# A change to a kernel

A Trainium2 kernel in raw Bass. Each change is traced through the code before it is run; then its result is given, and at the end why.

## The inputs

From the reference program:

~~~python
kernel_name = 'mk_recurrent_d2_jaxref_r8_dc5f8d'
~~~

The reference program's inputs, by name, type and shape:

~~~text
L0_attn_x: float32 [2, 1024, 128]
L0_attn_WQ: float32 [128, 128]
L0_attn_WK: float32 [128, 128]
L0_attn_WV: float32 [128, 128]
L0_attn_WO: float32 [128, 128]
L0_ffn_gate: float32 [128, 8]
L0_ffn_experts_w1: float32 [8, 128, 512]
L0_ffn_experts_w2: float32 [8, 512, 128]
L0_ffn_experts_w3: float32 [8, 128, 512]
L1_attn_W_omega: float32 [128, 128]
L1_attn_b_omega: float32 [128]
L1_attn_log_scale: float32 [128]
L1_attn_ln_gamma: float32 [512]
L1_attn_ln_beta: float32 [512]
L1_attn_W1: float32 [256, 512]
L1_attn_b1: float32 [256]
L1_attn_W2: float32 [128, 256]
L1_attn_b2: float32 [128]
L1_ffn_router_w: float32 [128, 8]
L1_ffn_w0_kernel: float32 [8, 128, 688]
L1_ffn_w1_kernel: float32 [8, 128, 688]
L1_ffn_wo_kernel: float32 [8, 688, 128]
~~~

## The kernel

This version passes the check below. Parts that the changes do not touch are left out, as marked.

~~~python
from contextlib import ExitStack
import numpy as np
import concourse.bass as bass
from concourse import mybir
ALU = mybir.AluOpType
ACT = mybir.ActivationFunctionType
F32 = mybir.dt.float32
BF16 = mybir.dt.bfloat16
I32 = mybir.dt.int32
AX_X = mybir.AxisListType.X
P = 128
B, S, D = 2, 1024, 128
T = B * S
NT = T // P
H, DK = 16, 8
HG = 4
NG = B * (H // HG)
QT = S // P
E = 8
I0 = 512
NB0 = 2 * T // P + E
XB0, YB0 = 8, 4
# ... lines 23 to 26 left out
HT = 6
HS = [(115 * min(k, 4) + 114 * max(k - 4, 0), 115 if k < 4 else 114) for k in range(HT)]
ROW = D + 2
BIG = 3.0e38
EPS = 1e-5
W_META, ID_META = D, D + 1
SCALE = float(DK) ** -0.5
C_ID, C_UP, C_LT, C_SEL, C_K128, C_BLK, C_SLOT, C_DUMP = 0, 128, 256, 384, 392, 408, 448, 576
C_W = 608
TWO_PI = 2.0 * float(np.pi)
# ... lines 37 to 39 left out
ROUND = 12582912.0
PI_DOWN = 3.1415925
HALF_PI = float(np.float32(np.pi / 2))
def exp_units(kt):
    return HG * (2 * min(kt, QT // 2) + max(kt - QT // 2, 0))
EXP_UNITS = exp_units(QT)
def max_tiles(k, kt):
    if kt < QT // 2:
        return k + 1, ([[7, 0], [6, 1], [5, 2], [4, 3]] if k < 1 else [[7], [4], [5], [2]])[kt]
    return k + 2, ([] if k < 0 else [[0], [6], [3], [1]][kt - QT // 2])
def step_plan(k):
    plan = []
    for kt in range(QT):
# ... lines 53 to 76 left out
def build(nc, x, WQ, WK, WV, WO, gate, w1, w2, w3, WomT, b_om, log_scale, gamma, beta, W1T, b1, W2T, b2,
# ... lines 78 to 80 left out
    qscr = nc.dram_tensor("q_parts", (3, P, T), BF16, kind="Internal").ap()
    kscr = nc.dram_tensor("k_parts", (H, 4, DK, T), BF16, kind="Internal").ap()
    xs = [nc.dram_tensor("slots0", (NB0 * P, ROW), F32, kind="Internal").ap(),
          nc.dram_tensor("slots1", (SLOTS1 + 2 * T, ROW), F32, kind="Internal").ap()]
    ys = [nc.dram_tensor("results0", (2 * T + NB0 * P, D), F32, kind="Internal").ap(),
          nc.dram_tensor("results1", (2 * T + SLOTS1, D), F32, kind="Internal").ap()]
    with ExitStack() as ctx:
        def sb(name, shape, dt=F32):
            return ctx.enter_context(nc.sbuf_tensor(name, shape, dt))
        def sem(name):
            return ctx.enter_context(nc.semaphore(name))
        C = sb("C", [P, C_W])
        ident = C[:, C_ID:C_ID + P]
        bc = sb("bc", [P, 4, P], BF16)
        ident_b, upper_b, before_b, ones_b = (bc[:, i, :] for i in range(4))
        ones_d = sb("ones_d", [P, P])
        ones_f = sb("ones_f", [P, P])
        idt = sb("idt", [P, 2 * NT], I32)
        rows = [sb("rows_a", [P, NT, ROW]), sb("rows_b", [P, NT, ROW])]
        xn = rows[0][:, :, 0:D]
        shared = sb("shared", [P, T])
        xnT = shared[:, :]
        attn = shared[:, :].rearrange("p (n d) -> p n d", d=D)
        stat = sb("stat", [P, NT, 6])
        mv = sb("mv", [P, NT, 2])
        rstd = sb("rstd", [P, 4, NT])
        rt = sb("rt", [P, 12, NT, E])
        rs = sb("rs", [P, 12, NT])
        sel_b = sb("sel_b", [P, 2, NT, E], BF16)
        cmp = sb("cmp", [P, NB0 * E])
        posn = sb("posn", [P, 2, NT], I32)
        blk_f = sb("blk_f", [P, 4, NB0])
        blk_e = sb("blk_e", [P, NB0], I32)
        gate_sb = sb("gate_sb", [P, 2, 32])
        AW, MW = 101 * 256, 66 * 256
        arena = sb("arena", [P, AW + MW])
        def region(at, words, dt=F32):
            a = arena[:, at:at + words]
            return a if dt is F32 else a.bitcast(dt)
        QK = region(0, 12288, BF16).rearrange("p (s j o t) -> p s j o t", s=3, j=HG, o=2)
        Pr = region(12288, 8192).rearrange("p (s j t) -> p s j t", s=2, j=HG)
# ... lines 122 to 124 left out
        V = region(20480, NT * H * 9).rearrange("p (n h d) -> p n h d", n=NT, h=H)
        OT = region(22784, 1024)
        mrow = region(23808, 1024, BF16).rearrange("p (s t) -> p s t", s=2)
        MP = region(24832, 1024, BF16).rearrange("p (s m c) -> p s m c", s=2, m=32)
        x_in = region(AW + 12288, 2048).rearrange("p (n d) -> p n d", d=D)
        wqkv = region(AW + 14336, 512).rearrange("p (w d) -> p w d", w=4)
        mpart = sb("mpart", [P, 32, 2])
        msm = sb("msm", [P, 4, 32])
        rc = sb("rc", [P, 4, HG])
        wo_sb = sb("wo_sb", [P, P])
        A2 = AW
        w1_sb = region(A2, 4096)
        w3_sb = region(A2 + 4096, 4096)
        w2_sb = region(A2 + 8192, 4096)
        o = A2 + 12288
        xb0 = region(o, XB0 * ROW).rearrange("p (s c) -> p s c", s=XB0); o += XB0 * ROW
# ... lines 141 to 146 left out
        attnT = region(0, 2048)
# ... lines 148 to 174 left out
        banks = ctx.enter_context(nc.psum_tensor("banks", [P, 8, 512], F32))
        psE = banks[:, 0:4, :].rearrange("p (s a) c -> p s (a c)", s=2)
        psM = banks[:, 4:6, :]
        psO = banks[:, 6:8, :].rearrange("p a c -> p (a c)")
        ring_e = [banks[:, i, :] for i in range(3)]
        ring_m = [banks[:, 3 + i, :] for i in range(3)]
        names = """sum_ps sum_sb ld_const ld_x ld_proj ld_moe0 ld_posr ld_L1 pads_in xn_ready xT_ps xT_sb proj_ps
            p1_done rem_done v_ps v_sb ld_gate lg_ps lg_sb selb_ready pre_ps pre_sb routed
            m_ready m_free e_ready e_free pv_done o_evac turned mp_ready mrow_ready mrow_in
            aT_ps aT_sb s_ps s_done rows_ready scattered blkpos_ready a_ps a_sb g_ps u_ps
            sg_done hid_done ht_ps ht_done y_ps y_done f_done gated ew_free om_ps om_done
            phi_ready abs_ready trig_done ctx_ready sq_done st_ps wprep cb_ps rb_diag rb_ps
            rb_sb h1_ps h1_pre h1_act h2_ps s1_done out_done dve_chain gates_exp gates_d v_ones
            r_done p2_done k_zero mem_set zero_o x2_done wg_ps wg_done el_done sqrt_in sqrt_out
            y1_done a1_ps a1_sb u1_ps g1_ps hid1_done act1_done gate_zero lt_ps lt_sb"""
        Z = {n: sem(n) for n in names.split()}
        qk_store = [sem(f"qk_store{i}") for i in range(B)]
        slot_in = [sem(f"slot_in{i}") for i in range(3)]
        xb_in = [sem(f"xb_in{i}") for i in range(XB0)]
        yb_out = [sem(f"yb_out{i}") for i in range(YB0)]
# ... lines 195 to 200 left out
        def chain(eng, name):
            count = [0]
            def link(ins):
                count[0] += 1
                ins.then_inc(Z[name], 1)
                eng.wait_ge(Z[name], count[0])
            return link
        def over_tiles(a):
            return a.unsqueeze(1).to_broadcast([P, NT, E])
        def over_experts(a):
            return a.unsqueeze(2).to_broadcast([P, NT, E])
        @block.sync
        def _(sp):
            sp.dma_start(x_in, x_t).then_inc(Z["ld_x"], 16)
            sp.dma_start(C[:, :], consts).then_inc(Z["ld_const"], 16)
            sp.dma_start(idt[:, :], ids).then_inc(Z["ld_const"], 16)
            sp.dma_start(wqkv[:, 0, :], WQ).then_inc(Z["ld_proj"], 16)
            sp.dma_start(wqkv[:, 1, :], WK).then_inc(Z["ld_proj"], 16)
            sp.dma_start(wqkv[:, 2, :], WV).then_inc(Z["ld_proj"], 16)
            sp.dma_start(wo_sb[:, :], WO).then_inc(Z["ld_proj"], 16)
            sp.wait_ge(Z["gate_zero"], 1)
            sp.dma_start(gate_sb[:, 0, 0:E], gate).then_inc(Z["ld_gate"], 16)
            sp.dma_start(gate_sb[:, 1, 0:E], router).then_inc(Z["ld_gate"], 16)
            def store_parts(b):
                cols = slice(b * S, (b + 1) * S)
                sp.wait_ge(Z["rem_done"], 4 * (b + 1))
                sp.wait_ge(Z["k_zero"], 1)
                sp.dma_start(qscr.rearrange("g p t -> p g t")[:, :, cols], parts_q[:, :, cols]).then_inc(qk_store[b], 16)
                for g in range(4):
                    sp.dma_start(bass.AP(kscr.tensor, g * DK * T + b * S, [[4 * DK * T, H], [T, DK], [1, S]]),
                                 parts_k[:, g, cols]).then_inc(qk_store[b], 16)
            def load_group(g):
# ... lines 233 to 236 left out
                if g >= 3:
                    sp.wait_ge(Z["e_ready"], EXP_UNITS * (g - 2))
                for j in range(HG):
                    h = HG * hq + j
                    for q in range(3):
                        sp.dma_start(QK[32 * q:32 * q + 32, slot, j, 0, :],
                                     bass.AP(qscr.tensor, q * P * T + h * DK * T + b * S,
                                             [[0, 4], [T, DK], [1, S]])).then_inc(slot_in[slot], 16)
                    sp.dma_start(QK[0:96, slot, j, 1, :],
                                 bass.AP(kscr.tensor, h * 4 * DK * T + b * S,
                                         [[0, 3], [T, 4 * DK], [1, S]])).then_inc(slot_in[slot], 16)
            store_parts(0)
            load_group(0)
            store_parts(1)
            sp.dma_start(xs[0], pad_rows).then_inc(Z["pads_in"], 16)
            load_group(1)
            load_group(2)
            for g in range(NG):
                sp.wait_ge(Z["mrow_ready"], 2 * (g + 1))
                for j in range(HG):
                    sp.dma_start(QK[96:99, g % 3, j, 0, :], mrow[32 * j:32 * j + 3, g % 2, :]).then_inc(Z["mrow_in"], 16)
                if 3 <= g + 2 < NG:
                    load_group(g + 2)
# ... lines 260 to 280 left out
            def load_block(c, j):
                sp.dma_start(xb0[:, c, :], xs[0][bass.ds(j * P, P), :]).then_inc(xb_in[c], 16)
# ... lines 283 to 294 left out
            def load_expert(s, e):
                first = bass.ds(e, 1)
                for w, k in enumerate((w0k, w1k)):
                    sp.dma_start(ew[s][w], k[first, :, :].rearrange("e m h -> m (e h)")).then_inc(w_in[s], 16)
                sp.dma_start(ew[s][2][0:115, 0:4, :],
                             wok[first, 0:460, :].rearrange("e (k p) m -> p (e k) m", p=115)).then_inc(w_in[s], 16)
                sp.dma_start(ew[s][2][0:114, 4:6, :],
                             wok[first, 460:H1, :].rearrange("e (k p) m -> p (e k) m", p=114)).then_inc(w_in[s], 16)
            def load_slots(s, e):
                sp.dma_start(xb1[:, s, :, :],
                             xs[1][bass.ds(e * 4 * P, 4 * P), :].rearrange("(m p) c -> p m c", p=P)).then_inc(e1_in[s], 16)
            load_expert(0, 0)
            load_expert(1, 1)
            sp.wait_ge(Z["scattered"], 16 * 4 * NT)
            load_slots(0, 0)
            load_slots(1, 1)
# ... lines 311 to 322 left out
            for c in range(4):
                sp.wait_ge(Z["x2_done"], c + 1)
                sp.dma_start(out_t[:, 4 * c:4 * c + 4, :], x1[:, 4 * c:4 * c + 4, :]).then_inc(Z["out_done"], 16)
            sp.wait_ge(Z["out_done"], 64)
        @block.gpsimd
        def _(pool):
            pool.memset(parts_k[:, 3, :], 0.0).then_inc(Z["k_zero"], 1)
            pool.memset(V, 1.0).then_inc(Z["v_ones"], 1)
            pool.memset(mpart[:, :, :], -BIG).then_inc(Z["mem_set"], 1)
            pool.memset(MP, 0.0).then_inc(Z["mem_set"], 1)
            for s in range(3):
                pool.wait_ge(Z["mem_set"], 2 + s)
                pool.memset(QK[96:99, s, :, 1, :], 1.0).then_inc(Z["mem_set"], 1)
            def scatter_rows(l):
                for a in range(2):
                    if l == 1:
                        pool.wait_ge(Z["routed"], 2 + a)
                    for n in range(NT):
                        pool.indirect_dma_start(xs[l], bass.IndirectOffsetOnAxis(ap=posn[:, a, n:n + 1], axis=0),
                                                rows[a][:, n, :], None).then_inc(Z["scattered"], 16)
            pool.wait_ge(Z["pads_in"], 48)
            pool.wait_ge(Z["routed"], 1)
            pool.wait_ge(Z["rows_ready"], 1)
            scatter_rows(0)
            def scatter_results(c, j):
                pool.wait_ge(Z["y_done"], j + 1)
                pool.nop(nofuse=True)
                pool.indirect_dma_start(ys[0], bass.IndirectOffsetOnAxis(ap=yb0[:, c, ID_META:ROW].bitcast(I32), axis=0),
                                        yb0[:, c, 0:D], None).then_inc(yb_out[c], 16)
            with pool.Fori(0, NB0 // YB0) as i:
                for c in range(YB0):
                    scatter_results(c, YB0 * i + c)
            pool.wait_ge(Z["rows_ready"], 2)
            scatter_rows(1)
            with pool.Fori(0, E // 2) as i:
                for s in range(2):
                    pool.wait_ge(Z["y1_done"], 2 * i + s + 1)
                    pool.nop(nofuse=True)
                    for m in range(4):
                        pool.indirect_dma_start(
                            ys[1], bass.IndirectOffsetOnAxis(ap=yb1[:, s, m, ID_META:ROW].bitcast(I32), axis=0),
                            yb1[:, s, m, 0:D], None).then_inc(y1_out[s], 16)
        @block.scalar
        def _(act):
            def sqrt_of(times):
                act.wait_ge(Z["sqrt_in"], times)
                act.activation(rstd[:, 1, :], rstd[:, 0, :], ACT.Sqrt).then_inc(Z["sqrt_out"], 1)
            sqrt_of(1)
            act.wait_ge(Z["v_ones"], 1)
            def across_copy(c):
                act.wait_ge(Z["xT_ps"], c + 1)
                act.copy(xnT[:, 512 * c:512 * c + 512], psM[:, 0, :]).then_inc(Z["xT_sb"], 1)
            across_copy(0)
            for c in range(4):
                cols = slice(512 * c, 512 * c + 512)
                for v in (2 * c, 2 * c + 1):
                    part = (parts_q, parts_k)[v % 2]
                    act.wait_ge(Z["proj_ps"], v + 1)
                    act.copy(part[:, 0, cols], psE[:, v % 2, 0:512]).then_inc(Z["p1_done"], 1)
                if c < 3:
                    across_copy(c + 1)
                for v in (2 * c, 2 * c + 1):
                    part = (parts_q, parts_k)[v % 2]
                    act.wait_ge(Z["r_done"], v + 1)
                    act.copy(part[:, 1, cols], rem[:, v % 2, :]).then_inc(Z["p2_done"], 1)
                act.wait_ge(Z["v_ps"], c + 1)
                act.copy(V[:, 4 * c:4 * c + 4, :, 0:DK],
                         psM[:, 1, :].rearrange("p (n h d) -> p n h d", n=4, h=H)).then_inc(Z["v_sb"], 1)
            act.wait_ge(Z["xn_ready"], 1)
            act.copy(rows[1][:, :, 0:D], xn).then_inc(Z["rows_ready"], 1)
            act.wait_ge(qk_store[0], 80)
            act.wait_ge(qk_store[1], 80)
# ... lines 395 to 421 left out
            def x_copy(c, j):
                act.wait_ge(Z["a_ps"], j + 1)
                if not isinstance(j, int) or j >= 2:
                    act.wait_ge(Z["u_ps"], j - 1)
                act.copy(xT0[:, c % 2, :], psO[:, 0:P]).then_inc(Z["a_sb"], 1)
            def silu(c, j):
                act.wait_ge(Z["g_ps"], j + 1)
                if not isinstance(j, int) or j >= 2:
                    act.wait_ge(Z["hid_done"], j - 1)
                act.activation(sg0[:, c % 2, :], psE[:, c % 2, 0:512], ACT.Silu).then_inc(Z["sg_done"], 1)
            def h_copy(c, j):
                act.wait_ge(Z["ht_ps"], j + 1)
                if not isinstance(j, int) or j >= 2:
                    act.wait_ge(Z["y_ps"], j - 1)
                act.copy(hT0[:, c % 2, :], psM[:, c % 2, :]).then_inc(Z["ht_done"], 1)
# ... lines 437 to 450 left out
            def gate_half(times, c):
                act.wait_ge(Z["f_done"], 2 * times + c + 1)
                act.activation(ya[:, 8 * c:8 * c + 8, :], ya[:, 8 * c:8 * c + 8, :], ACT.Silu).then_inc(Z["gated"], 1)
# ... lines 454 to 472 left out
            def x_copy1(s, e):
                act.wait_ge(Z["a1_ps"], e + 1)
                if not isinstance(e, int) or e >= 2:
                    act.wait_ge(Z["u1_ps"], HT * (e - 1))
                act.copy(xT1[:, s, :], psM[:, 0, :]).then_inc(Z["a1_sb"], 1)
            def gelu1(e, k):
                act.wait_ge(Z["g1_ps"], HT * e + k + 1)
                if not isinstance(e, int) or HT * e + k >= 2:
                    act.wait_ge(Z["hid1_done"], HT * e + k - 1)
                act.activation(act1[0:HS[k][1], k % 2, :], psE[0:HS[k][1], k % 2, 0:512],
                               ACT.Gelu_apprx_tanh).then_inc(Z["act1_done"], 1)
# ... lines 484 to 519 left out
        def _(dve):
            link = chain(dve, "dve_chain")
            def layer_norm(src, times):
                for n in range(NT):
                    ins = dve.bn_stats(stat[:, n, :], src[:, n, :])
                link(ins)
                for n in range(NT):
                    ins = dve.bn_aggr(mv[:, n, :], stat[:, n, :])
                link(ins)
                root(mv[:, :, 1], times)
                for n in range(NT):
                    ins = dve.tensor_scalar(xn[:, n, :], src[:, n, :], mv[:, n, 0:1], rstd[:, 2, n:n + 1],
                                            ALU.subtract, ALU.mult)
                ins.then_inc(Z["xn_ready"], 1)
            def root(var, times):
                dve.tensor_scalar(rstd[:, 0, :], var, EPS, None, ALU.add).then_inc(Z["sqrt_in"], 1)
                dve.wait_ge(Z["sqrt_out"], times)
                link(dve.reciprocal(rstd[:, 2, :], rstd[:, 1, :]))
                link(dve.tensor_tensor(rstd[:, 3, :], rstd[:, 2, :], rstd[:, 2, :], ALU.mult))
                link(dve.tensor_tensor(rstd[:, 3, :], rstd[:, 3, :], rstd[:, 0, :], ALU.mult))
                link(dve.tensor_scalar(rstd[:, 3, :], rstd[:, 3, :], -0.5, 1.5, ALU.mult, ALU.add))
                link(dve.tensor_tensor(rstd[:, 2, :], rstd[:, 2, :], rstd[:, 3, :], ALU.mult))
            def first_max(values, best, onehot, t1, t2):
                link(dve.tensor_reduce(best, values, AX_X, ALU.max))
                link(dve.tensor_tensor(t1, values, over_experts(best), ALU.is_equal))
                link(dve.tensor_tensor(t1, t1, over_tiles(C[:, C_SEL:C_SEL + E]), ALU.mult))
                link(dve.tensor_reduce(t2, t1, AX_X, ALU.max))
                link(dve.tensor_tensor(onehot, t1, over_experts(t2), ALU.is_equal))
            def picked(dst, onehot, values, t):
                link(dve.tensor_tensor(t, onehot, values, ALU.mult))
                link(dve.tensor_reduce(dst, t, AX_X, ALU.add))
            R = [rt[:, i, :, :] for i in range(12)]
            r_ = [rs[:, i, :] for i in range(12)]
            tileS = [C[:, C_DUMP:C_DUMP + NT], C[:, C_DUMP + NT:C_DUMP + 2 * NT]]
            dve.memset(gate_sb[:, :, :], 0.0).then_inc(Z["gate_zero"], 1)
            dve.memset(ones_d[:, :], 1.0 / 512.0)
            link(dve.memset(ones_f[:, :], 1.0))
            dve.wait_ge(Z["ld_const"], 32)
            dve.tensor_copy(ident_b, ident)
            dve.tensor_copy(upper_b, C[:, C_UP:C_UP + P])
            dve.tensor_copy(before_b, C[:, C_LT:C_LT + P])
            link(dve.memset(ones_b, 1.0))
            dve.wait_ge(Z["ld_x"], 16)
            layer_norm(x_in, 1)
            for c in range(4):
                cols = slice(512 * c, 512 * c + 512)
                for v in (2 * c, 2 * c + 1):
                    part = (parts_q, parts_k)[v % 2]
                    dve.wait_ge(Z["p1_done"], v + 1)
                    if v >= 2:
                        dve.wait_ge(Z["p2_done"], v - 1)
                        dve.wait_ge(Z["rem_done"], v - 1)
                    dve.tensor_tensor(rem[:, v % 2, :], psE[:, v % 2, 0:512], part[:, 0, cols],
                                      ALU.subtract).then_inc(Z["r_done"], 1)
                for v in (2 * c, 2 * c + 1):
                    part = (parts_q, parts_k)[v % 2]
                    dve.wait_ge(Z["p2_done"], v + 1)
                    dve.wait_ge(Z["r_done"], v + 1)
                    dve.tensor_tensor(part[:, 2, cols], rem[:, v % 2, :], part[:, 1, cols],
                                      ALU.subtract).then_inc(Z["rem_done"], 1)
            dve.wait_ge(Z["lg_ps"], 1)
            dve.tensor_copy(rt[:, 0, :, :], psO[:, 0:NT * E].rearrange("p (n e) -> p n e", e=E)).then_inc(Z["lg_sb"], 1)
            dve.wait_ge(Z["lg_sb"], 1)
            dve.memset(psO[:, :], 0.0).then_inc(Z["zero_o"], 1)
            def route0(part):
                if part == 0:
                    first_max(R[0], r_[0], R[2], R[4], r_[4])
                elif part == 1:
                    link(dve.scalar_tensor_tensor(R[1], R[2], -BIG, R[0], ALU.mult, ALU.add))
                    first_max(R[1], r_[1], R[3], R[4], r_[4])
                    dve.tensor_tensor(sel_b[:, 0, :, :], R[2], R[3], ALU.add).then_inc(Z["selb_ready"], 1)
                    dve.tensor_tensor(r_[2], r_[1], r_[0], ALU.subtract).then_inc(Z["gates_d"], 1)
                elif part == 2:
                    dve.wait_ge(Z["gates_exp"], 1)
                    link(dve.tensor_scalar(r_[4], r_[3], 1.0, None, ALU.add))
                    link(dve.reciprocal(r_[5], r_[4]))
                    dve.tensor_copy(rows[0][:, :, W_META], r_[5])
                    dve.tensor_tensor(rows[1][:, :, W_META], r_[3], r_[5], ALU.mult)
                    for a in range(2):
                        dve.tensor_copy(rows[a][:, :, ID_META:ROW].bitcast(I32),
                                        idt[:, NT * a:NT * a + NT].unsqueeze(2))
                elif part == 3:
                    for e in range(E):
                        ins = dve.tensor_tensor_scan(R[7][:, :, e], ones_f[:, 0:NT], R[6][:, :, e], 0.0, ALU.mult, ALU.add)
                    link(ins)
                    link(dve.tensor_tensor(R[5], R[5], R[7], ALU.add))
                    link(dve.tensor_tensor(R[5], R[5], R[6], ALU.subtract))
                    c8 = cmp[:, 0:E * 16].rearrange("p (e k) -> p e k", e=E)
                    link(dve.tensor_tensor(c8, R[7][:, NT - 1, :].unsqueeze(2).to_broadcast([P, E, 16]),
                                           C[:, C_K128:C_K128 + 16].unsqueeze(1).to_broadcast([P, E, 16]), ALU.is_gt))
                    link(dve.tensor_reduce(blk_f[:, 0, 0:E], c8, AX_X, ALU.add))
                    link(dve.tensor_tensor_scan(blk_f[:, 1, 0:E], ones_f[:, 0:E], blk_f[:, 0, 0:E], 0.0, ALU.mult, ALU.add))
                    link(dve.tensor_tensor(blk_f[:, 2, 0:E], blk_f[:, 1, 0:E], blk_f[:, 0, 0:E], ALU.subtract))
                    link(dve.tensor_scalar(blk_f[:, 2, 0:E], blk_f[:, 2, 0:E], float(P), None, ALU.mult))
                    link(dve.tensor_tensor(R[5], R[5], over_tiles(blk_f[:, 2, 0:E]), ALU.add))
                elif part == 4:
                    picked(r_[6], R[2], R[5], R[8])
                    picked(r_[7], R[3], R[5], R[8])
                    dve.tensor_copy(posn[:, 0, :], r_[6])
                    dve.tensor_copy(posn[:, 1, :], r_[7]).then_inc(Z["routed"], 1)
                else:
                    c40 = cmp[:, :].rearrange("p (j e) -> p j e", e=E)
                    link(dve.tensor_tensor(c40, C[:, C_BLK:C_BLK + NB0].unsqueeze(2).to_broadcast([P, NB0, E]),
                                           blk_f[:, 1, 0:E].unsqueeze(1).to_broadcast([P, NB0, E]), ALU.is_ge))
                    link(dve.tensor_reduce(blk_f[:, 3, :], c40, AX_X, ALU.add))
                    dve.tensor_scalar(blk_e[:, :], blk_f[:, 3, :], float(E - 1), None, ALU.min).then_inc(Z["blkpos_ready"], 1)
            unit = 0
            dve.wait_ge(Z["mem_set"], 5)
            def unit_ready():
                dve.wait_ge(Z["m_ready"], unit + 1)
                return ring_m[unit % 3]
            for k in range(-1, NG + 1):
                for step in step_plan(k):
                    if step[0] == "p1":
                        _, g, j, i, half = step
                        n = min(512, (i + 1) * P - 512 * half)
                        ps = unit_ready()
                        dve.tensor_reduce(mpart[:, j * QT + i, half:half + 1], ps[:, 0:n], AX_X,
                                          ALU.max).then_inc(Z["m_free"], 1)
                        unit += 1
                    elif step[0] == "route":
                        route0(step[1])
                    elif step[0] == "counts":
                        ps = unit_ready()
                        dve.tensor_copy(R[5], ps[:, 0:128].rearrange("p (n e) -> p n e", e=E))
                        dve.tensor_copy(R[6], ps[:, 256:384].rearrange("p (n e) -> p n e", e=E)).then_inc(Z["pre_sb"], 1)
                        dve.wait_ge(Z["pre_sb"], 1)
                        dve.sem_inc(Z["m_free"], 1)
                        unit += 1
                    elif step[0] == "negmax":
                        g = step[1]
                        mp = MP[:, g % 2, :, :]
                        dve.wait_ge(Z["m_free"], unit)
                        link(dve.tensor_reduce(msm[:, 0, :], mpart[:, :, :], AX_X, ALU.max))
                        link(dve.tensor_scalar(mp[:, :, 0], msm[:, 0, :], -1.0, None, ALU.mult))
# ... lines 655 to 657 left out
                    elif step[0] == "maxrow":
                        _, g, half = step
                        ps = unit_ready()
                        if g >= 2:
                            dve.wait_ge(Z["mrow_in"], 64 * (g - 1))
                        dve.tensor_copy(mrow[:, g % 2, 512 * half:512 * half + 512], ps).then_inc(Z["mrow_ready"], 1)
                        dve.wait_ge(Z["mrow_ready"], 2 * g + half + 1)
                        dve.sem_inc(Z["m_free"], 1)
                        unit += 1
                    elif step[0] == "turn":
                        _, g, half = step
                        b, hq = divmod(g, H // HG)
                        ps = unit_ready().rearrange("p (n j c) -> p n j c", n=4, j=HG)
                        dve.wait_ge(Z["m_free"], unit)
                        link(dve.reciprocal(rc[:, :, :], ps[:, :, :, DK]))
                        n0 = QT * b + 4 * half
# ... lines 674 to 677 left out
            def hidden(c, j):
                dve.wait_ge(Z["sg_done"], j + 1)
                dve.wait_ge(Z["u_ps"], j + 1)
                if not isinstance(j, int) or j >= 2:
                    dve.wait_ge(Z["ht_ps"], j - 1)
                dve.tensor_tensor(hid0[:, c % 2, :], psE[:, c % 2, 512:1024], sg0[:, c % 2, :],
                                  ALU.mult).then_inc(Z["hid_done"], 1)
            def result(c, j, uses):
                dve.wait_ge(Z["y_ps"], j + 1)
                if not isinstance(uses, int) or uses:
                    dve.wait_ge(yb_out[c % YB0], 16 * uses)
                xb, yb = xb0[:, c % XB0, :], yb0[:, c % YB0, :]
                dve.tensor_scalar(yb[:, 0:D], psO[:, 512:512 + D], xb[:, W_META:ID_META], None, ALU.mult)
                dve.tensor_copy(yb[:, ID_META:ROW].bitcast(I32), xb[:, ID_META:ROW].bitcast(I32)).then_inc(Z["y_done"], 1)
# ... lines 692 to 704 left out
            def combine(sem_, value, c):
                tiles = slice(8 * c, 8 * c + 8)
                dve.wait_ge(sem_, value)
                dve.tensor_tensor(ya[:, tiles, :], ya[:, tiles, :], yb[:, tiles, :], ALU.add).then_inc(Z["f_done"], 1)
            def finish(layer, c):
                tiles = slice(4 * c, 4 * c + 4)
                dve.wait_ge(Z["gated"], 2 * layer + c // 2 + 1)
                link(dve.tensor_tensor(ya[:, tiles, :], ya[:, tiles, :], s_sb[:, tiles, :], ALU.mult))
                return dve.tensor_tensor(x1[:, tiles, :], x1[:, tiles, :], ya[:, tiles, :], ALU.add)
# ... lines 714 to 754 left out
            def pair(a):
                return a.rearrange("p (g i) e -> p g i e", i=2)
# ... lines 757 to 774 left out
                dve.tensor_tensor(rows[a][:, :, W_META], r_[a], r_[5], ALU.mult).then_inc(Z["routed"], 1)
# ... lines 776 to 794 left out
            def turned_tokens():
                dve.wait_ge(Z["trig_done"], 1)
                dve.tensor_tensor(ctxT[:, 0, :], xnT, cosT, ALU.mult)
                link(dve.tensor_tensor(ctxT[:, 1, :], xnT, sinT, ALU.mult))
            def summed(c, t):
                for b in range(B):
                    cols = slice(S * b, S * b + S)
                    ins = dve.tensor_tensor_scan(t[:, cols], ones_f[:, 0:1].to_broadcast([P, S]), ctxT[:, c, cols], 0.0, ALU.mult, ALU.add)
                link(ins)
                tv = t.rearrange("p (b t) -> p b t", b=B)
                link(dve.tensor_tensor(tv, tv, rpos.unsqueeze(1).to_broadcast([P, B, S]), ALU.mult))
            def by_cosine():
                dve.tensor_tensor(ctxT[:, 2, :], tmpA, cosT, ALU.mult)
                link(dve.tensor_tensor(ctxT[:, 3, :], tmpB, cosT, ALU.mult))
            def by_sine_a():
                link(dve.tensor_tensor(tmpA, tmpA, sinT, ALU.mult))
            def by_sine_b():
                link(dve.tensor_tensor(tmpB, tmpB, sinT, ALU.mult))
            def returned_a():
                dve.tensor_tensor(ctxT[:, 2, :], ctxT[:, 2, :], tmpB, ALU.add).then_inc(Z["ctx_ready"], 1)
            def returned_b():
                dve.tensor_tensor(ctxT[:, 3, :], ctxT[:, 3, :], tmpA, ALU.subtract).then_inc(Z["ctx_ready"], 1)
            def context_norm():
                dve.wait_ge(Z["st_ps"], 1)
                for a in range(2):
                    ins = dve.tensor_copy(r_[a].rearrange("p (c n) -> p c n", c=4),
                                          psO[:, 512 * a:512 * a + 512].rearrange("p (n c r) -> p c n r", n=4, c=4)[:, :, :, 0])
                link(ins)
                link(dve.tensor_tensor(r_[2], r_[0], r_[0], ALU.mult))
                link(dve.tensor_tensor(r_[3], r_[1], r_[2], ALU.subtract))
                root(r_[3], 3)
                for n in range(NT):
                    ins = dve.tensor_scalar(sinT[:, P * n:P * n + P], ident, rstd[:, 2, n:n + 1], None, ALU.mult)
                ins.then_inc(Z["rb_diag"], 1)
            def hidden1(s, e, k):
                dve.wait_ge(Z["act1_done"], HT * e + k + 1)
                dve.wait_ge(Z["u1_ps"], HT * e + k + 1)
                if not isinstance(e, int) or e >= 2:
                    dve.wait_ge(Z["ew_free"], e - 1)
                dve.tensor_tensor(hT1[0:HS[k][1], s, k, :], psE[0:HS[k][1], k % 2, 512:1024], act1[0:HS[k][1], k % 2, :],
                                  ALU.mult).then_inc(Z["hid1_done"], 1)
            def result1(s, e, uses):
                dve.wait_ge(Z["ew_free"], e + 1)
                if not isinstance(uses, int) or uses:
                    dve.wait_ge(y1_out[s], 64 * uses)
                for m in range(4):
                    dve.tensor_scalar(yb1[:, s, m, 0:D], psM[:, 1, P * m:P * m + P], xb1[:, s, m, W_META:ID_META], None, ALU.mult)
                dve.tensor_copy(yb1[:, s, :, ID_META:ROW].bitcast(I32), xb1[:, s, :, ID_META:ROW].bitcast(I32)).then_inc(Z["y1_done"], 1)
# ... lines 843 to 873 left out
            def scaled(u):
                c, o = divmod(u, 2)
                cols = slice(512 * c, 512 * c + 512)
                dve.wait_ge(Z["h1_ps"], u + 1)
                dve.wait_ge(Z["rb_sb"], c + 1)
                dve.tensor_tensor(h1g[:, o, cols], psE[:, u % 2, 0:512], cosT[:, cols], ALU.mult).then_inc(Z["h1_pre"], 1)
            def attended(c):
                dve.wait_ge(Z["h2_ps"], c + 1)
                tiles = slice(4 * c, 4 * c + 4)
                dve.tensor_tensor(s_sb[:, tiles, :], psM[:, c % 2, :].rearrange("p (n d) -> p n d", d=D),
                                  s_sb[:, tiles, :], ALU.add).then_inc(Z["s1_done"], 1)
                dve.wait_ge(Z["s1_done"], c + 1)
# ... lines 886 to 898 left out
        def _(pe):
            def across(n, dst):
                return pe.transpose(dst, xn[:, n, :], ident)
# ... lines 902 to 904 left out
            def across_chunk(c):
                for n in range(4):
                    ins = across(4 * c + n, psM[:, 0, P * n:P * n + P])
                ins.then_inc(Z["xT_ps"], 1)
            across_chunk(0)
            for c in range(4):
# ... lines 911 to 923 left out
                ins.then_inc(Z["v_ps"], 1)
            def logits(ps):
                for n in range(NT):
                    ins = pe.matmul(ps[:, E * n:E * n + E], xnT[:, P * n:P * n + P], gate_sb[:, 0, 0:E], start=True, stop=True)
                ins.then_inc(Z["lg_ps"], 1)
            def counts(l, n, ps):
                pe.wait_ge(Z["selb_ready"], l + 1)
                chosen = sel_b[:, 0:n // 128, :, :].rearrange("p a n e -> p (a n e)")
                pe.matmul(ps[:, 0:n], before_b, chosen, start=True, stop=True)
                pe.matmul(ps[:, 256:256 + n], ones_b, chosen, start=True, stop=True).then_inc(Z["pre_ps"], 1)
            pe.wait_ge(Z["ld_gate"], 32)
            logits(psO[:, 0:512])
            pe.wait_ge(Z["v_sb"], 4)
            pe.wait_ge(Z["rem_done"], 8)
            pe.wait_ge(Z["mem_set"], 5)
            unit = 0
            e = 0
            loaded = -1
            def unit_free():
                if unit >= 3:
                    pe.wait_ge(Z["m_free"], unit - 2)
                return ring_m[unit % 3]
            for k in range(-1, NG + 1):
                if 0 <= k < NG:
                    pe.wait_ge(Z["mrow_in"], 64 * (k + 1))
                for step in step_plan(k):
                    if step[0] == "exp":
                        _, kt, j, half = step
                        q, slot = P * kt + 512 * half, k % 3
                        n = min(512, S - q)
                        if e >= 3:
                            pe.wait_ge(Z["e_free"], e - 2)
                        ins = pe.matmul(ring_e[e % 3][:, 0:n], QK[0:99, slot, j, 1, P * kt:P * kt + P],
                                        QK[0:99, slot, j, 0, q:q + n], start=True, stop=half > 0)
                        if half == 0:
                            ins = pe.matmul(ring_e[e % 3][:, 0:P], upper_b, ident_b, start=False, stop=True)
                        ins.then_inc(Z["e_ready"], 1)
                        e += 1
                    elif step[0] == "p1":
                        _, g, j, i, half = step
                        slot = g % 3
                        if g > loaded:
                            pe.wait_ge(slot_in[slot], 256 * (g // 3 + 1))
                            loaded = g
                        n = min(512, (i + 1) * P - 512 * half)
                        diag = i // 4 == half
                        ps = unit_free()
                        ins = pe.matmul(ps[:, 0:n], QK[0:96, slot, j, 0, P * i:P * i + P],
                                        QK[0:96, slot, j, 1, 512 * half:512 * half + n], start=True, stop=not diag)
                        if diag:
                            ins = pe.matmul(ps[:, n - P:n], ident_b, upper_b, start=False, stop=True)
                        ins.then_inc(Z["m_ready"], 1)
                        unit += 1
                    elif step[0] == "counts":
                        ps = unit_free()
                        counts(0, 128, ps)
                        pe.wait_ge(Z["pre_ps"], 1)
                        pe.sem_inc(Z["m_ready"], 1)
# ... lines 982 to 991 left out
                        unit += 1
                    elif step[0] == "pv":
                        _, g, kt = step
                        b, hq = divmod(g, H // HG)
                        r = QT * g + kt
                        pe.wait_ge(Z["e_free"], EXP_UNITS * g + exp_units(kt + 1))
                        if kt == 0 and g > 0:
                            pe.wait_ge(Z["o_evac"], g)
                        elif kt == 0:
                            pe.wait_ge(Z["zero_o"], 1)
                        for half in range(kt // 4, 2):
                            q0, q1 = max(P * kt, 512 * half), 512 * half + 512
                            for j in range(HG):
# ... lines 1005 to 1008 left out
                    elif step[0] == "turn":
# ... lines 1010 to 1015 left out
                        ins.then_inc(Z["turned"], 1)
                        pe.wait_ge(Z["turned"], 2 * g + half + 1)
                        pe.sem_inc(Z["m_ready"], 1)
                        unit += 1
            pe.wait_ge(Z["m_free"], unit)
            for c in range(4):
                if c >= 2:
# ... lines 1023 to 1026 left out
            for c in range(4):
                pe.wait_ge(Z["aT_sb"], max(c + 1, min(4, c + 3)))
                if c >= 2:
                    pe.wait_ge(Z["s_done"], c - 1)
                for n in range(4):
                    q = P * (4 * c + n)
                    ins = pe.matmul(psM[:, c % 2, P * n:P * n + P], attnT[:, q:q + P], wo_sb[:, :], start=True, stop=True)
                ins.then_inc(Z["s_ps"], 1)
            def turn_in(c, j, uses):
                pe.wait_ge(xb_in[c % XB0], 16 * uses)
                if not isinstance(j, int) or j >= 1:
                    pe.wait_ge(Z["a_sb"], j)
                pe.transpose(psO[:, 0:P], xb0[:, c % XB0, 0:D], ident).then_inc(Z["a_ps"], 1)
            expert = [pe.alloc_register(f"expert{c}") for c in range(4)]
            def read_expert(c, j):
                pe.reg_load(expert[c % 4], blk_e[0:1, bass.ds(j, 1)])
            def up(c, j, last=False):
                e = pe.snap(expert[c % 4], min_val=0, max_val=E - 1)
                pe.wait_ge(Z["a_sb"], j + 1)
                if not isinstance(j, int) or j >= 2:
                    pe.wait_ge(Z["sg_done"], j - 1)
                pe.matmul(psE[:, c % 2, 0:512], xT0[:, c % 2, :], w1_sb[:, bass.ds(e * 512, 512)], start=True, stop=True).then_inc(Z["g_ps"], 1)
                if not isinstance(j, int) or j >= 2:
                    pe.wait_ge(Z["hid_done"], j - 1)
                pe.matmul(psE[:, c % 2, 512:1024], xT0[:, c % 2, :], w3_sb[:, bass.ds(e * 512, 512)], start=True, stop=True).then_inc(Z["u_ps"], 1)
                if not last:
                    read_expert(c + 1, j + 1)
            def turn_hidden(c, j):
                pe.wait_ge(Z["hid_done"], j + 1)
                if not isinstance(j, int) or j >= 2:
                    pe.wait_ge(Z["ht_done"], j - 1)
                for k in range(4):
                    ins = pe.transpose(psM[:, c % 2, P * k:P * k + P], hid0[:, c % 2, P * k:P * k + P], ident)
                ins.then_inc(Z["ht_ps"], 1)
            def down(c, j):
                e = pe.snap(expert[c % 4], min_val=0, max_val=E - 1)
                pe.wait_ge(Z["ht_done"], j + 1)
                if not isinstance(j, int) or j >= 1:
                    pe.wait_ge(Z["y_done"], j)
                for k in range(4):
                    ins = pe.matmul(psO[:, 512:512 + D], hT0[:, c % 2, P * k:P * k + P],
                                    w2_sb[:, bass.ds(e * 512 + k * P, P)], start=(k == 0), stop=(k == 3))
                ins.then_inc(Z["y_ps"], 1)
# ... lines 1070 to 1131 left out
            def turn_in1(s, e, uses):
                pe.wait_ge(e1_in[s], 16 * uses)
                if not isinstance(e, int) or e >= 1:
                    pe.wait_ge(Z["a1_sb"], e)
                for m in range(4):
                    ins = pe.transpose(psM[:, 0, P * m:P * m + P], xb1[:, s, m, 0:D], ident)
                ins.then_inc(Z["a1_ps"], 1)
            def up1(s, e, k, uses):
                h0, hn = HS[k]
                if k == 0:
                    pe.wait_ge(w_in[s], 64 * uses)
                    pe.wait_ge(Z["a1_sb"], e + 1)
                if not isinstance(e, int) or HT * e + k >= 2:
                    pe.wait_ge(Z["act1_done"], HT * e + k - 1)
                pe.matmul(psE[0:hn, k % 2, 0:512], ew[s][0][:, h0:h0 + hn], xT1[:, s, :], start=True, stop=True).then_inc(Z["g1_ps"], 1)
                if not isinstance(e, int) or HT * e + k >= 2:
                    pe.wait_ge(Z["hid1_done"], HT * e + k - 1)
                pe.matmul(psE[0:hn, k % 2, 512:1024], ew[s][1][:, h0:h0 + hn], xT1[:, s, :], start=True, stop=True).then_inc(Z["u1_ps"], 1)
            def down1(s, e):
                pe.wait_ge(Z["hid1_done"], HT * (e + 1))
                if not isinstance(e, int) or e >= 1:
                    pe.wait_ge(Z["y1_done"], e)
                for m in range(4):
                    for k in range(HT):
                        hn = HS[k][1]
                        ins = pe.matmul(psM[:, 1, P * m:P * m + P], hT1[0:hn, s, k, P * m:P * m + P], ew[s][2][0:hn, k, :],
                                        start=(k == 0), stop=(k == HT - 1))
                ins.then_inc(Z["ew_free"], 1)
# ... lines 1160 to 1202 left out
            def layer_1(u):
                c, o = divmod(u, 2)
                if u >= 2:
                    pe.wait_ge(Z["h1_pre"], u - 1)
                for f in range(4):
                    ins = pe.matmul(psE[:, u % 2, 0:512], W1g[:, f, P * o:P * o + P], ctxT[:, f, 512 * c:512 * c + 512],
                                    start=(f == 0), stop=(f == 3))
                ins.then_inc(Z["h1_ps"], 1)
            def layer_2(c):
                pe.wait_ge(Z["h1_act"], 2 * c + 2)
                if c >= 2:
                    pe.wait_ge(Z["s1_done"], c - 1)
                for n in range(4):
                    q = P * (4 * c + n)
                    for o in range(2):
                        ins = pe.matmul(psM[:, c % 2, P * n:P * n + P], h1g[:, o, q:q + P], W2T_sb[:, o, :], start=(o == 0), stop=(o == 1))
                ins.then_inc(Z["h2_ps"], 1)
# ... lines 1220 to 1226 left out
_INS = ["L0_attn_x", "L0_attn_WQ", "L0_attn_WK", "L0_attn_WV", "L0_attn_WO", "L0_ffn_gate", "L0_ffn_experts_w1",
# ... lines 1228 to 1230 left out
_TURNED = {"L1_attn_W_omega", "L1_attn_W1", "L1_attn_W2"}
# ... lines 1232 to 1241 left out
    slot = np.arange(E)[None, :] * G1 * C1 + (n[:, None] * G1 // NT) * C1
# ... lines 1243 to 1251 left out
def kernel(**inputs):
# ... lines 1253 to 1258 left out
    def give(name, a):
        a = _np.ascontiguousarray(a)
        arrays[f"in_{name}_dram"] = a
        args[name] = nc.dram_tensor(f"in_{name}_dram", a.shape, _mybir.dt.from_np(a.dtype), kind="ExternalInput").ap()
# ... lines 1263 to 1267 left out
    out = nc.dram_tensor("out_0_dram", (B, S, D), _mybir.dt.float32, kind="ExternalOutput").ap()
# ... lines 1269 to 1274 left out
~~~

## The check

Each version is built for the chip and then run in the instruction-level simulator with its race detector on. The run must end, and the outputs must be finite and agree with the reference within bounds. A version can fail by a data race, a semaphore race, a deadlock, NaN or inf, wrong values, a read of memory that it has not written, or a refusal by the build. The simulator fills memory that was never written with NaN and refuses most reads of bytes that still belong to an earlier tile.

## Change 1, to the kernel above

~~~diff
--- before.py
+++ after.py
@@ -104,8 +104,8 @@
         stat = sb("stat", [P, NT, 6])
         mv = sb("mv", [P, NT, 2])
         rstd = sb("rstd", [P, 4, NT])
-        rt = sb("rt", [P, 12, NT, E])
-        rs = sb("rs", [P, 12, NT])
+        rt = sb("rt", [P, 11, NT, E])
+        rs = sb("rs", [P, 8, NT])
         sel_b = sb("sel_b", [P, 2, NT, E], BF16)
         cmp = sb("cmp", [P, NB0 * E])
         posn = sb("posn", [P, 2, NT], I32)
@@ -128,10 +128,12 @@
         MP = region(24832, 1024, BF16).rearrange("p (s m c) -> p s m c", s=2, m=32)
         x_in = region(AW + 12288, 2048).rearrange("p (n d) -> p n d", d=D)
         wqkv = region(AW + 14336, 512).rearrange("p (w d) -> p w d", w=4)
+        masked = region(AW + 14848, 768, BF16).rearrange("p (s c) -> p s c", s=3)
+        tail_mask = region(AW + 15616, 512)
         mpart = sb("mpart", [P, 32, 2])
         msm = sb("msm", [P, 4, 32])
         rc = sb("rc", [P, 4, HG])
-        wo_sb = sb("wo_sb", [P, P])
+        wo_sb = region(AW + 16160, P)
         A2 = AW
         w1_sb = region(A2, 4096)
         w3_sb = region(A2 + 4096, 4096)
@@ -217,7 +219,7 @@
             sp.dma_start(wqkv[:, 0, :], WQ).then_inc(Z["ld_proj"], 16)
             sp.dma_start(wqkv[:, 1, :], WK).then_inc(Z["ld_proj"], 16)
             sp.dma_start(wqkv[:, 2, :], WV).then_inc(Z["ld_proj"], 16)
-            sp.dma_start(wo_sb[:, :], WO).then_inc(Z["ld_proj"], 16)
+            sp.dma_start(wo_sb, WO).then_inc(Z["ld_proj"], 16)
             sp.wait_ge(Z["gate_zero"], 1)
             sp.dma_start(gate_sb[:, 0, 0:E], gate).then_inc(Z["ld_gate"], 16)
             sp.dma_start(gate_sb[:, 1, 0:E], router).then_inc(Z["ld_gate"], 16)
@@ -548,8 +550,8 @@
             def picked(dst, onehot, values, t):
                 link(dve.tensor_tensor(t, onehot, values, ALU.mult))
                 link(dve.tensor_reduce(dst, t, AX_X, ALU.add))
-            R = [rt[:, i, :, :] for i in range(12)]
-            r_ = [rs[:, i, :] for i in range(12)]
+            R = [rt[:, i, :, :] for i in range(11)]
+            r_ = [rs[:, i, :] for i in range(8)]
             tileS = [C[:, C_DUMP:C_DUMP + NT], C[:, C_DUMP + NT:C_DUMP + 2 * NT]]
             dve.memset(gate_sb[:, :, :], 0.0).then_inc(Z["gate_zero"], 1)
             dve.memset(ones_d[:, :], 1.0 / 512.0)
@@ -557,6 +559,8 @@
             dve.wait_ge(Z["ld_const"], 32)
             dve.tensor_copy(ident_b, ident)
             dve.tensor_copy(upper_b, C[:, C_UP:C_UP + P])
+            dve.memset(tail_mask[:, 0:512 - P], 0.0)
+            dve.tensor_copy(tail_mask[:, 512 - P:512], C[:, C_UP:C_UP + P])
             dve.tensor_copy(before_b, C[:, C_LT:C_LT + P])
             link(dve.memset(ones_b, 1.0))
             dve.wait_ge(Z["ld_x"], 16)
@@ -634,8 +638,13 @@
                         _, g, j, i, half = step
                         n = min(512, (i + 1) * P - 512 * half)
                         ps = unit_ready()
-                        dve.tensor_reduce(mpart[:, j * QT + i, half:half + 1], ps[:, 0:n], AX_X,
-                                          ALU.max).then_inc(Z["m_free"], 1)
+                        part = mpart[:, j * QT + i, half:half + 1]
+                        if i // 4 == half:
+                            ins = dve.tensor_tensor_reduce(masked[:, unit % 3, 0:n], ps[:, 0:n], tail_mask[:, 512 - n:512], 1.0, -BIG,
+                                                           ALU.add, ALU.max, part)
+                        else:
+                            ins = dve.tensor_reduce(part, ps[:, 0:n], AX_X, ALU.max)
+                        ins.then_inc(Z["m_free"], 1)
                         unit += 1
                     elif step[0] == "route":
                         route0(step[1])
@@ -966,12 +975,9 @@
                             pe.wait_ge(slot_in[slot], 256 * (g // 3 + 1))
                             loaded = g
                         n = min(512, (i + 1) * P - 512 * half)
-                        diag = i // 4 == half
                         ps = unit_free()
                         ins = pe.matmul(ps[:, 0:n], QK[0:96, slot, j, 0, P * i:P * i + P],
-                                        QK[0:96, slot, j, 1, 512 * half:512 * half + n], start=True, stop=not diag)
-                        if diag:
-                            ins = pe.matmul(ps[:, n - P:n], ident_b, upper_b, start=False, stop=True)
+                                        QK[0:96, slot, j, 1, 512 * half:512 * half + n], start=True, stop=True)
                         ins.then_inc(Z["m_ready"], 1)
                         unit += 1
                     elif step[0] == "counts":
@@ -1030,7 +1036,7 @@
                     pe.wait_ge(Z["s_done"], c - 1)
                 for n in range(4):
                     q = P * (4 * c + n)
-                    ins = pe.matmul(psM[:, c % 2, P * n:P * n + P], attnT[:, q:q + P], wo_sb[:, :], start=True, stop=True)
+                    ins = pe.matmul(psM[:, c % 2, P * n:P * n + P], attnT[:, q:q + P], wo_sb, start=True, stop=True)
                 ins.then_inc(Z["s_ps"], 1)
             def turn_in(c, j, uses):
                 pe.wait_ge(xb_in[c % XB0], 16 * uses)
~~~

### Trace

1. The hunks, in the diff's order.
 - `rt` shrinks from 12 to 11 planes of [NT, E], and `rs` from 12 to 8 planes of [NT].
 - `masked` is new: arena AW+14848, 768 words, bf16, three slots of 512. `tail_mask` is new: AW+15616, 512 fp32 words. `wo_sb` becomes `region(AW + 16160, P)` in place of its own tensor.
 - The WO load and the WO matmul operand use the new view without a second index.
 - The lists `R` and `r_` get 11 and 8 entries.
 - DVE fills `tail_mask` with a memset and a copy of C_UP.
 - DVE "p1": a diagonal unit uses `tensor_tensor_reduce` with the mask; other units keep `tensor_reduce`. Semaphore `m_free`, ring banks 3 to 5.
 - PE "p1": the second matmul that added the mask is gone. The first now has `stop=True` and carries the `m_ready` increment.

2. Bounds of the new regions. AW = 25856 and MW = 16896. `masked` covers AW+14848 to 15616: 768 words are 1536 bf16, which is 3 x 512, so the rearrange divides. `tail_mask` covers 15616 to 16128, and `wo_sb` covers 16160 to 16288, below 16896. `x_in` is 12288 to 14336 and `wqkv` is 14336 to 14848. None of these overlap. Total SBUF falls, since `rt`, `rs` and the old `wo_sb` give space back and the arena keeps its size.

3. Do other tenants of the arena touch these words while they are live? `rem`, `parts_q` and `parts_k` are defined in left-out lines. Their uses give sizes: 3 x 2048 bf16 = 3072 words, 4 x 2048 bf16 = 4096, and 2 x 512 fp32 = 1024. The sum is 8192, exactly the size of `Pr`. ACT waits `qk_store[0]` and `qk_store[1]` at 80 after its projection copies, which is the wait such an alias with `Pr` would need. That is consistent with all three lying at 12288 to 20480, but the definitions are not printed, so it stays a likelihood.

4. The layer 0 expert buffers. `w1_sb`, `w3_sb` and `w2_sb` end at AW+12288. `xb0` takes 8 x 130 = 1040 words and ends at AW+13328. These are DMA targets and stay below 14848. The buffers in the left-out lines (`yb0` 520, `xT0` 256, then 1024-word ones) may reach `masked` and `tail_mask`. Could they be written too early? `xT0` is written after `a_ps`, `sg0` after `g_ps`, `hid0` after `sg_done` and `u_ps`, and `hT0` after `ht_ps`. All of those come from PE instructions, or for `sg_done` from ACT behind `g_ps`, after `pe.wait_ge(Z["m_free"], unit)`, by which point every masked reduction has finished. The WO matmuls also precede them on PE, whose matmuls complete in program order. These possible overlaps close.

5. `wo_sb` life. SP writes it at the start under `ld_proj`, and PE reads it in the `s_ps` loop after attention. The printed loads do not reach AW+16160 before then. Lines 260 to 280 are left out, so an early load there cannot be excluded. The operand is [P, 128] as before, so `attnT` times `wo_sb` keeps its shape.

6. `tail_mask` written before read. `dve.wait_ge(Z["ld_const"], 32)` covers both loads on that semaphore (C and `idt`, 16 each), so C_UP has landed. The memset writes columns 0 to 384 and the copy writes 384 to 512, which is disjoint and complete. Is the later read a bare same-engine read-after-write? The following `link(dve.memset(ones_b, 1.0))` increments `dve_chain` on completion and waits for it. The VectorE queue is strict FIFO by the Trainium skill, and many later links and waits precede the first "p1". The read is ordered.

7. Mask position. A diagonal unit has `i // 4 == half`. For i=0, half=0: n=128 and `tail_mask[:, 384:512]` is the upper block alone. For i=3, half=0: n=512, the whole row, zeros in 0 to 384 and the block in the last 128. For i=4, half=1: n = 640-512 = 128. For i=7, half=1: n=512. The removed matmul wrote `ps[:, n - P:n]` with identity transposed times `upper_b`, that is, upper[q, k] added at the last 128 columns. The new addition lands in the same place with the same orientation. For i=5, half=0: not diagonal, n = min(512, 768) = 512, plain reduction as before.

8. Values. The fp32 C_UP replaces its bf16 copy, so hidden columns get nearly the same offset. The maximum is a softmax shift: the exp matmul still adds `upper_b` itself and reads the shift through `mrow`. A small rounding of the maximum would cancel between numerator and denominator. The start value -BIG is finite, and bf16 has the fp32 exponent range, so the scratch output does not overflow from a finite mask near that size. Each row keeps its own diagonal key unmasked, so the maximum is a real score.

9. Legality of the new instruction. in0 is PSUM fp32 and in1 is SBUF fp32, so only one tensor input is in PSUM, as the Trainium skill requires of VectorE. The output is bf16 in SBUF, so the PSUM word-write rule does not apply. The accumulator output is an fp32 [P, 1] slice of `mpart`. All start at partition 0. The argument order (scale, initial value, two operators, accumulator) cannot be checked from the printed lines. The bf16 output is only scratch and the reduction is a max into fp32, so a low-precision accumulation refusal has little ground, yet it is not excluded.

10. Slot reuse of `masked`. Unit 1 and unit 4 share slot 1, at the same distance as unit 0 and unit 3, which are not diagonal. Is a write by the later unit ordered after one by the earlier? For unit 3, PE runs `pe.wait_ge(Z["m_free"], unit - 2)`, so m_free >= 1, which is unit 0's completion. Only then does PE issue the matmul that makes `m_ready` reach 4, for which DVE waits. In the middle, unit 40 needs m_free >= 38, the completion of unit 37, which has the same residue. The last trip follows the same rule. Units of kind counts, maxrow and turn also increment `m_free` once, counts and maxrow after their completion wait. The write-after-write closes through the ring of three.

11. `mpart` consumption. Before "negmax" DVE runs `dve.wait_ge(Z["m_free"], unit)`, so all accumulator results are present. The Trainium skill describes an accumulator op as a main instruction plus an accumulator read; the increment on the call must follow that read, which is the builder's matter. Column half=1 for i<4 keeps the -BIG from Pool, behind `mem_set` 5.

12. PE side. With the second matmul gone, a unit has one matmul with `start=True, stop=True`, and `m_ready` fires at its completion. One increment per unit remains. No bank is shared by PE and DVE at one time, because `unit_free` guards each bank. `upper_b` and `ident_b` are still used by "exp".

13. Shrunk lists. The printed uses reach R[8] and r_[7]. `context_norm` uses r_[0] to r_[3]. Lines 714 to 754 and 757 to 774 may use R[9] or R[10], which exist. An R[11] or r_[8] there would raise an index error at build; no printed line does so.

14. Weighing. No printed line yields a certain fault. The riskiest new access is the repeated write of `masked[:, unit % 3]`, closed by `pe.wait_ge(Z["m_free"], unit - 2)` together with `m_ready`. The remaining risks, in order, are a build refusal over the new instruction or an index in left-out lines, then an arena tenant in left-out lines overlapping `wo_sb` or the mask. The forecast is a pass.

Verdict before the run: it passes the check (chance of passing: 80 in 100).

### Result

The version passed the check. It also gave the right result on a Trainium2 chip.

## Why change 1 passed

A near version failed with a data race:

~~~text
RaceCondition: Single-core race (core 0)
WRITE(masked) without proper synchronization with prior op WRITE(masked) which is DVE instruction #82, but this WRITE is only synchronized with DVE instructions through #79.
Prior Instruction I-2574 : DVE TENSOR_TENSOR_REDUCE_ADD_MAX wait:S[m_ready]>=2 out=[dt.bfloat16@masked_set:[[512, 128], [1, 512]], dt.float32@mpart_set+15:[[64, 128], [1, 1]]] in=[dt.float32@banks_set+2048:[[4096, 128], [1, 512]], dt.float32@tail_mask_set:[[512, 128], [1, 512]], -300000000000000000000000000000000000000, 1] isa_opcode=174 verify=True op_name=TENSOR_TENSOR_REDUCE_ADD_MAX rd1_en=True subdim=0 shape=CustomDveShape.TTSS imm2=0.0 row=1 perf_max=0 stateful=False 
[cut]
~~~

From that version to this one (the hunks that bear on the fault; 7 others are left out):

~~~diff
--- before.py
+++ after.py
@@ -113,7 +113,5 @@
         blk_e = sb("blk_e", [P, NB0], I32)
         gate_sb = sb("gate_sb", [P, 2, 32])
-        tail_mask = sb("tail_mask", [P, 512])
-        masked = sb("masked", [P, 512], BF16)
-        AW, MW = 101 * 256, 64 * 256
+        AW, MW = 101 * 256, 66 * 256
         arena = sb("arena", [P, AW + MW])
         def region(at, words, dt=F32):
@@ -131,4 +129,6 @@
         x_in = region(AW + 12288, 2048).rearrange("p (n d) -> p n d", d=D)
         wqkv = region(AW + 14336, 512).rearrange("p (w d) -> p w d", w=4)
+        masked = region(AW + 14848, 768, BF16).rearrange("p (s c) -> p s c", s=3)
+        tail_mask = region(AW + 15616, 512)
         mpart = sb("mpart", [P, 32, 2])
         msm = sb("msm", [P, 4, 32])
@@ -653,5 +641,5 @@
                         part = mpart[:, j * QT + i, half:half + 1]
                         if i // 4 == half:
-                            ins = dve.tensor_tensor_reduce(masked[:, 0:n], ps[:, 0:n], tail_mask[:, 512 - n:512], 1.0, -BIG,
+                            ins = dve.tensor_tensor_reduce(masked[:, unit % 3, 0:n], ps[:, 0:n], tail_mask[:, 512 - n:512], 1.0, -BIG,
                                                            ALU.add, ALU.max, part)
                         else:
~~~

`masked` is scratch that no printed line reads, yet each diagonal "p1" unit writes it, and no `link` follows those reductions. DVE orders unit u only through `m_ready`. PE raises that after `pe.wait_ge(Z["m_free"], unit - 2)`, so by the ring alone unit u is ordered after units up to u-3 and no later one. `masked[:, unit % 3, 0:n]` returns to a slot exactly at distance 3: unit 4 after unit 1, unit 40 after unit 37. Diagonal units that are closer use different slots.

The near version had one slot, `masked[:, 0:n]`. The message's prior write waits for `m_ready>=2` and reads `banks_set+2048`, which is bank 4: unit 1. Its output `mpart_set+15` is i=7, half=1, with n=512. The later write is cut from the message; it is likely unit 2, which has no `m_free` wait behind it and so is synchronized only through #79, before #82.

The deciding rule, that two writes by DVE to the same bytes need a completion order, comes from the message. The ring distance comes from the code. This version passed in the simulator and gave the right result on the chip.

The trace in hindsight. The forecast was right. Step 10 decided it: wait `unit - 2` gives `m_free` >= 1 for unit 3 and >= 38 for unit 40, and 37 and 40 share residue 1. Steps 3, 4, 5 and 13 rested on left-out lines: the projection aliases, the later arena tenants, early loads near `wo_sb`, and uses of `R` and `r_`. Step 10's claim about "turn" also did, since the printed part stops before its release. Step 9 left the argument order and a precision refusal open, and step 11 left the increment after the accumulator open. The pass settles that the build accepts these lines and that the checker sees no conflict; the printed lines still do not show where the later tenants lie.

To carry over. When a vector reduction gains a scratch output that nothing reads, check its repeated writes for a completion order: where nothing but the PSUM ring's semaphores orders them, the number of scratch slots must not be less than the unit distance that those semaphores already order.
